# Pair order across the five sweeps: diagonal blocks of the next sweep pulled into the last row of the current one, with scratch operands and a new accumulator assignment

A Trainium2 kernel in raw Bass, reviewed for correctness before it was run.

## The reference

~~~python
import numpy as np
import jax
import jax.numpy as jnp
def _softmax(x, axis=-1):
    return jax.nn.softmax(x, axis=axis)
def _gelu(x):
    return jax.nn.gelu(x, approximate=True)
def _silu(x):
    return jax.nn.silu(x)
def _sigmoid(x):
    return jax.nn.sigmoid(x)
def _layernorm(x, axis=-1, eps=1e-5):
    m = jnp.mean(x, axis=axis, keepdims=True)
    v = jnp.var(x, axis=axis, keepdims=True)
    return (x - m) / jnp.sqrt(v + eps)
def _scatter_add(tgt, idx, src, axis=0):
    return tgt.at[idx].add(src)
def _segment_sum(src, seg, n):
    return jax.ops.segment_sum(src, seg, n)
kernel_name = 'mk_adj_resnorm_d4_adj_64_e7ca5b'
def setup_inputs(seed: int = 0):
    np.random.seed(seed)
    _w = jnp.asarray
    def _rec_inputs():
        import jax
        import jax.numpy as jnp
        _gk = jax.random.key(seed)
        x = -0.000929 + 1 * jax.random.normal(jax.random.fold_in(_gk, 1), (8192, 64), jnp.float32)
        _a = jax.random.bernoulli(jax.random.fold_in(_gk, 2), 0.00195312, (8192, 8192))
        _a = jnp.logical_or(_a, jnp.eye(8192, dtype=bool))
        _af = _a.astype(jnp.float32)
        _af = _af * jax.random.uniform(jax.random.fold_in(_gk, 3), (8192, 8192), jnp.float32, 0.05, 1)
        adj = _af
        return x, adj
    x, adj = _rec_inputs()
    def _L0_gnn_setup():
        import jax, jax.numpy as jnp
        import numpy as np
        N, D, H = (16384, 64, 256)
        GAIN = 0.2
        key = jax.random.key(seed)
        ks = jax.random.split(key, 6)
        X = jax.random.normal(ks[0], (N, D), dtype=jnp.float32)
        t = jax.random.uniform(ks[1], (1,), dtype=jnp.float32)
        Wt = jax.random.uniform(ks[2], (N, N), dtype=jnp.float32)
        B = GAIN * jnp.eye(D, dtype=jnp.float32) + 0.01 * jax.random.normal(ks[3], (D, D), dtype=jnp.float32)
        W1 = jax.random.normal(ks[4], (D + 1, H), dtype=jnp.float32) * (1.0 / np.sqrt(D + 1))
        b1 = jnp.zeros((H,), dtype=jnp.float32)
        W2 = jax.random.normal(ks[5], (H, D), dtype=jnp.float32) * (1.0 / np.sqrt(H))
        b2 = jnp.zeros((D,), dtype=jnp.float32)
        return {'X': X, 't': t, 'Wt': Wt, 'B': B, 'W1': W1, 'b1': b1, 'W2': W2, 'b2': b2}
    _L0_gnn_all = _L0_gnn_setup()
    _L0_gnn_in = {k: v for k, v in _L0_gnn_all.items() if k in ('t', 'B', 'W1', 'b1', 'W2', 'b2', )}
    del _L0_gnn_all
    def _L1_gnn_setup():
        import jax, jax.numpy as jnp
        import numpy as np
        N, F_IN, F_OUT, K = (16384, 64, 64, 3)
        key = jax.random.key(seed)
        k1, k2, k3, k4 = jax.random.split(key, 4)
        x = jax.random.normal(k1, (N, F_IN), dtype=jnp.float32)
        L_tilde = jax.random.normal(k2, (N, N), dtype=jnp.float32) / np.float32(np.sqrt(N))
        stdv = 1.0 / np.sqrt(F_OUT)
        weights = jax.random.uniform(k3, (K + 1, F_IN, F_OUT), dtype=jnp.float32, minval=-stdv, maxval=stdv)
        bias = jax.random.uniform(k4, (F_OUT,), dtype=jnp.float32, minval=-stdv, maxval=stdv)
        return {'x': x, 'L_tilde': L_tilde, 'weights': weights, 'bias': bias}
    _L1_gnn_all = _L1_gnn_setup()
    _L1_gnn_in = {k: v for k, v in _L1_gnn_all.items() if k in ('weights', 'bias', )}
    del _L1_gnn_all
    def _L2_gnn_setup():
        import jax, jax.numpy as jnp
        import numpy as np
        N, D_IN, D_OUT = (16384, 64, 64)
        AVG_DEG = 32.0
        L2_EPS = 1e-12
        key = jax.random.key(seed)
        kx, ka, kw, kb = jax.random.split(key, 4)
        X = jax.random.normal(kx, (N, D_IN), dtype=jnp.float32)
        adj = (jax.random.uniform(ka, (N, N)) < AVG_DEG / N).astype(jnp.float32)
        bound = 1.0 / np.sqrt(2 * D_IN)
        W = jax.random.uniform(kw, (2 * D_IN, D_OUT), dtype=jnp.float32, minval=-bound, maxval=bound)
        b = jax.random.uniform(kb, (D_OUT,), dtype=jnp.float32, minval=-bound, maxval=bound)
        return {'X': X, 'adj': adj, 'W': W, 'b': b}
    _L2_gnn_all = _L2_gnn_setup()
    _L2_gnn_in = {k: v for k, v in _L2_gnn_all.items() if k in ('W', 'b', )}
    del _L2_gnn_all
    def _L3_gnn_setup():
        import jax, jax.numpy as jnp
        import numpy as np
        N, D_IN, D_OUT = (8192, 64, 64)
        MAX_NEIGH = 100
        DECAY = 0.5
        key = jax.random.key(seed)
        k1, k2, k3, k4 = jax.random.split(key, 4)
        stdv = 1.0 / np.sqrt(D_OUT)
        inputs = {'input': jax.random.normal(k1, (N, D_IN), dtype=jnp.float32), 'adj': jax.random.randint(k2, (N, N), 0, 2).astype(jnp.float32), 'weight': jax.random.uniform(k3, (D_IN, D_OUT), minval=-stdv, maxval=stdv, dtype=jnp.float32), 'bias': jax.random.uniform(k4, (D_OUT,), minval=-stdv, maxval=stdv, dtype=jnp.float32)}
        return inputs
    _L3_gnn_all = _L3_gnn_setup()
    _L3_gnn_in = {k: v for k, v in _L3_gnn_all.items() if k in ('weight', 'bias', )}
    del _L3_gnn_all
    return {
        "x": x,
        "adj": adj,
        "L0_gnn_t": _L0_gnn_in["t"],
        "L0_gnn_B": _L0_gnn_in["B"],
        "L0_gnn_W1": _L0_gnn_in["W1"],
        "L0_gnn_b1": _L0_gnn_in["b1"],
        "L0_gnn_W2": _L0_gnn_in["W2"],
        "L0_gnn_b2": _L0_gnn_in["b2"],
        "L1_gnn_weights": _L1_gnn_in["weights"],
        "L1_gnn_bias": _L1_gnn_in["bias"],
        "L2_gnn_W": _L2_gnn_in["W"],
        "L2_gnn_b": _L2_gnn_in["b"],
        "L3_gnn_weight": _L3_gnn_in["weight"],
        "L3_gnn_bias": _L3_gnn_in["bias"],
    }
def reference(x, adj, L0_gnn_t, L0_gnn_B, L0_gnn_W1, L0_gnn_b1, L0_gnn_W2, L0_gnn_b2, L1_gnn_weights, L1_gnn_bias, L2_gnn_W, L2_gnn_b, L3_gnn_weight, L3_gnn_bias):
    import jax
    import jax.numpy as jnp
    def _L0_gnn_ref(X, t, Wt, B, W1, b1, W2, b2):
        import jax, jax.numpy as jnp
        import numpy as np
        N, D, H = (16384, 64, 256)
        GAIN = 0.2
        n = X.shape[0]
        tcol = jnp.broadcast_to(t.reshape(1, 1), (n, 1))
        h = jnp.tanh(jnp.concatenate([X, tcol], axis=1) @ W1 + b1)
        u_intra = h @ W2 + b2
        XB = X @ B.T
        u_comm = Wt @ XB - jnp.sum(Wt, axis=1, keepdims=True) * XB
        return u_intra + u_comm
    def _L1_gnn_ref(x, L_tilde, weights, bias):
        import jax, jax.numpy as jnp
        import numpy as np
        N, F_IN, F_OUT, K = (16384, 64, 64, 3)
        T_prev = x
        out = T_prev @ weights[0]
        T_curr = L_tilde @ x
        out = out + T_curr @ weights[1]
        for k in range(2, K + 1):
            T_next = 2.0 * (L_tilde @ T_curr) - T_prev
            out = out + T_next @ weights[k]
            T_prev, T_curr = (T_curr, T_next)
        return out + bias
    def _L2_gnn_ref(X, adj, W, b):
        import jax, jax.numpy as jnp
        import numpy as np
        N, D_IN, D_OUT = (16384, 64, 64)
        AVG_DEG = 32.0
        L2_EPS = 1e-12
        deg = jnp.clip(jnp.sum(adj, axis=1, keepdims=True) + 1.0, 1.0, None)
        h_neigh = (adj @ X + X) / deg
        concat = jnp.concatenate([X, h_neigh], axis=1)
        z = concat @ W + b
        out = jax.nn.relu(z)
        norm = jnp.linalg.norm(out, axis=1, keepdims=True)
        return out / jnp.maximum(norm, L2_EPS)
    def _L3_gnn_ref(input, adj, weight, bias):
        import jax, jax.numpy as jnp
        import numpy as np
        N, D_IN, D_OUT = (8192, 64, 64)
        MAX_NEIGH = 100
        DECAY = 0.5
        support = input @ weight
        mask = (adj != 0).astype(support.dtype)
        rank = jnp.cumsum(mask, axis=1)
        deg = rank[:, -1:]
        k = jnp.minimum(deg, float(MAX_NEIGH))
        pos = rank - (deg - k)
        w = mask * jnp.where(pos > 0, DECAY ** (k - pos), 0.0)
        out = w @ support + bias
        return out
    x = _layernorm(x + _L0_gnn_ref(x, L0_gnn_t, adj, L0_gnn_B, L0_gnn_W1, L0_gnn_b1, L0_gnn_W2, L0_gnn_b2), axis=-1)
    x = _layernorm(x + _L1_gnn_ref(x, adj, L1_gnn_weights, L1_gnn_bias), axis=-1)
    x = _layernorm(x + _L2_gnn_ref(x, adj, L2_gnn_W, L2_gnn_b), axis=-1)
    x = _layernorm(x + _L3_gnn_ref(x, adj, L3_gnn_weight, L3_gnn_bias), axis=-1)
    return x
_drawn_inputs = setup_inputs
def setup_inputs(seed=0):
    import zlib
    import numpy as np
    out = dict(_drawn_inputs(seed))
    spreads = {'L0_gnn_b1': (0.0, 0.1), 'L0_gnn_b2': (0.0, 0.1)}
    factors = {'L1_gnn_bias': 64.0, 'L2_gnn_b': 5.873}
    for name, (base, spread) in spreads.items():
        noise = np.random.default_rng([zlib.crc32(name.encode()), seed]).standard_normal(out[name].shape)
        drawn = base * np.exp(spread * noise) if base else spread * noise
        out[name] = jnp.asarray(drawn.astype(out[name].dtype))
    for name, factor in factors.items():
        out[name] = (out[name] * factor).astype(out[name].dtype)
    return out
~~~

## The kernel before

This version passed the check below.

Parts that the change does not touch are left out, as marked.

~~~python
import math
from collections import namedtuple
import concourse.bass as bass
from concourse import mybir
from concourse.alu_op_type import AluOpType as ALU
Pair = namedtuple("Pair", "c k r kind I J pr opens closes first_of_block")
def block_of(k, r, NB):
    return NB - 1 - r if k % 2 else r
def sweep_groups(k, NB):
    blocks = [block_of(k, r, NB) for r in range(NB)]
    out = []
    if k == 1:
        for r in range(3):
            out += [("S", r, blocks[r:])] + ([("P", r, blocks[:r])] if r else [])
        order = ("P3 P3 S3 P3 S3 S3 P4 S3 S3 P4 P4 S4 P4 S4 P5 S4 P5 S4 P5 P5 S5 P5 S5 P6 P6 S5 "
                 "P6 P6 P6 P6 S6 P7 P7 P7 S6 P7 P7 P7 P7 S7")
        left = {f"P{r}": blocks[:r] for r in range(3, NB)} | {f"S{r}": blocks[r:] for r in range(3, NB)}
        for name in order.split():
            out.append((name[0], int(name[1:]), left[name][:1]))
            left[name] = left[name][1:]
        assert not any(left.values())
        return out
    if k < 5:
        order = "D2 D1 D0 D3 D4 P1 D5 P2 D6 P3 D7 P4 P5 P6 P7"
    else:
        order = "D2 D1 D0 D3 D4 P1 D5 P2 P3 D6 P4 D7 P5 P6 P7"
    for name in order.split():
        r = int(name[1:])
        out.append((name[0], r, [blocks[r]] if name[0] == "D" else blocks[:r]))
    return out
def graph_layers(nc, at, x_cols, t_col, b_t, w1, w1_t, b1_c, w2, bias_rows, l1_w, l2_w, l3_w,
                 ident, rank_mats, pick, out):
    f32, f32r, bf16 = mybir.dt.float32, mybir.dt.float32r, mybir.dt.bfloat16
    ACT = mybir.ActivationFunctionType
    AX = mybir.AxisListType.X
    P = 128
    D = x_cols.shape[0]
    N = x_cols.shape[1]
    BLK = 1024
    NB = N // BLK
    G = N // P
    Q = BLK // P
    NP = 4
    NR = 7
    NH = 2
    NW = 4
    HALF = 512
    HID = w1.shape[1]
    HC = HID // P
    EPS = 1e-5
    L2_EPS = 1e-12
    CUT = 100
    MARK = 256
    LN2 = math.log(2.0)
    SCALE = float(2 ** (127 - CUT))
    at_off = [nc.sbuf_base]
    def place(name, shape, dt, at_byte=None):
        size = 2 if dt == bf16 else 4
        for n in shape[1:]:
            size *= n
        off = (at_off[0] + 31) // 32 * 32 if at_byte is None else at_byte
        if at_byte is None:
            at_off[0] = off + size
        return nc.alloc_sbuf_tensor_at(name, shape, dt, offset=off), off
    T, T_at = place("T", [P, G, 2, 2, D], f32r)
    XF, _ = place("XF", [P, G, 2, 2, D], f32, T_at)
    SV, SV_at = place("SV", [P, N], f32)
    O, _ = place("O", [P, G, D], f32)
    raw, raw_at = place("raw", [P, NR, 2, BLK], f32)
    lo, _ = place("lo", [P, NR, 2, BLK], f32r, raw_at)
    hi, _ = place("hi", [P, NH, 2, BLK], f32r)
    UT, UT_at = place("UT", [P, BLK], f32)
    TT, _ = place("TT", [D, BLK], f32, UT_at)
    OT, _ = place("OT", [P, BLK], f32, UT_at)
    ST1, GS_at = place("ST1", [P, Q, 2, D], f32)
    ST = [place("ST0", [P, Q, 2, D], f32, UT_at)[0], ST1]
    TX, _ = place("TX", [D + 1, BLK], f32, GS_at)
    hT, hT_at = place("hT", [P, HC, BLK], f32)
    xr, _ = place("xr", [P, Q, D], f32, hT_at)
    sq, _ = place("sq", [P, Q, D], f32, hT_at + 4 * Q * D)
    xo, _ = place("xo", [P, Q, D], f32, hT_at + 8 * Q * D)
    l1w_sb, _ = place("l1w_sb", [P, 4, D], f32, hT_at)
    rank_f, _ = place("rank_f", [P, 2, P], f32, hT_at + 16 * D)
    w1_sb, w1_at = place("w1_sb", [P, HID], f32)
    w1_lo, _ = place("w1_lo", [P, HID], f32r, w1_at)
    w2_sb, _ = place("w2_sb", [P, HC, D], f32)
    cx, _ = place("cx", [D, 2 * D], f32)
    hb_sb, _ = place("hb_sb", [P, 3, HC], f32)
    eye, _ = place("eye", [P, P], f32)
    pick1, _ = place("pick1", [P, D + 1], f32)
    comb2, _ = place("comb2", [P, 2 * D], f32)
    comb3, _ = place("comb3", [P, 2 * D], f32)
    comb4, _ = place("comb4", [P, D], f32)
    w02, _ = place("w02", [D, D], f32)
    l2w_sb, l2w_at = place("l2w_sb", [D + 1, 2 * D], f32)
    l2wb, _ = place("l2wb", [P, D], f32)
    l3w_sb, _ = place("l3w_sb", [D, D], f32)
    XS, _ = place("XS", [P, BLK], f32r, GS_at)
    w1_hi, _ = place("w1_hi", [P, HID], f32r, l2w_at)
    assert 4 * HID <= 4 * (2 * D + D + D)
    both, _ = place("both", [P, D], f32)
    rank_b, _ = place("rank_b", [P, 2, P], bf16)
    bias, _ = place("bias", [P, 4, D], f32)
    RS, _ = place("RS", [P, G], f32)
    RD, _ = place("RD", [P, G], f32)
    st1, _ = place("st1", [P, Q], f32)
    st2, _ = place("st2", [P, Q], f32)
    st3, _ = place("st3", [P, Q], f32)
    w_bias, _ = place("w_bias", [P, 1], f32)
    spare, _ = place("spare", [P, 1], f32)
    S, _ = place("S", [P, G, 2 * D], f32r, SV_at)
    block_bytes = Q * 4 * D * 4
    M, _ = place("M", [P, Q, BLK], bf16, T_at + 6 * block_bytes)
    Wf, _ = place("Wf", [P, NW, BLK], f32r, T_at + 4 * block_bytes)
    assert at_off[0] <= nc.sbuf_usable_end, (at_off, nc.sbuf_usable_end)
    sem = nc.alloc_semaphore
    raw_in = [sem(f"raw_in{s}") for s in range(NR)]
    hi_done, lo_done = sem("hi_done"), sem("lo_done")
    hi_used, pair_done = sem("hi_used"), sem("pair_done")
    sv_act, sv_dve = sem("sv_act"), sem("sv_dve")
    ut_act, ut_dve = sem("ut_act"), sem("ut_dve")
# ... lines 122 to 127 left out
    shi_done, s_done = sem("shi_done"), sem("s_done")
    st_done = sem("st_done")
    relu_done, sq_done, cen_done, keep_done = sem("relu_done"), sem("sq_done"), sem("cen_done"), sem("keep_done")
    xb_done, th_done, cx_ready, c_cx = sem("xb_done"), sem("th_done"), sem("cx_ready"), sem("c_cx")
    dve_chain, pool_chain = sem("dve_chain"), sem("pool_chain")
    c_x, c_bias = [sem(f"c_x{b}") for b in range(NB)], sem("c_bias")
    intra_done, t_low = sem("intra_done"), sem("t_low")
    c_hid, c_rest, c_w, c_late = sem("c_hid"), sem("c_rest"), sem("c_w"), sem("c_late")
    z_done, vh_done, xb_sum_done = sem("z_done"), sem("vh_done"), sem("xb_sum_done")
    xh_done, xs_done = sem("xh_done"), sem("xs_done")
    pool_ready, const_ready = sem("pool_ready"), sem("const_ready")
    half = [sem(f"half{h}") for h in range(2)]
    rank_done, wt_done, weigh_done = sem("rank_done"), sem("wt_done"), sem("weigh_done")
    ot_done, rows_done, rows_used = sem("ot_done"), sem("rows_done"), sem("rows_used")
    out_ready, out_all, out_last = sem("out_ready"), sem("out_all"), sem("out_last")
    ACC = [nc.alloc_psum_tensor(f"ACC{a}", [P, BLK], f32) for a in range(2)]
    PSF = nc.alloc_psum_tensor("PSF", [P, Q, P], f32)
    PST = nc.alloc_psum_tensor("PST", [P, BLK], f32)[:]
    PSF_flat = PSF[:].rearrange("p q n -> p (q n)")
    def ph(slot):
        return slice(D * slot, D * slot + D)
    def u_slot(k):
        return (k - 1) % 2
    def v_of(k):
        return 1 - u_slot(k)
    def cols(I):
        return slice(I * BLK, (I + 1) * BLK)
    def gs(I):
        return slice(I * Q, (I + 1) * Q)
    pairs, acc_of, group_end, row_end, group_order = [], {}, {}, {}, []
    turn = 0
    for k in range(1, 6):
        for kind, r, blocks in sweep_groups(k, NB):
            whole = [J for other, row, piece in sweep_groups(k, NB) if (other, row) == (kind, r) for J in piece]
            if (k, kind, r) not in acc_of:
                acc_of[k, kind, r] = turn % 2
                turn += 1
                group_order.append((k, kind, r))
            for J in blocks:
                for pr in range(NP):
                    pairs.append(Pair(len(pairs), k, r, kind, block_of(k, r, NB), J, pr,
                                      J == whole[0] and pr == 0, J == whole[-1] and pr == NP - 1, pr == 0))
            group_end[k, kind, r] = row_end[k, r] = pairs[-1].c
    n_pairs = len(pairs)
    def two_operands(p):
        return p.kind == "P" and p.k < 5
    split_no = {}
    for p in pairs:
        if two_operands(p):
            split_no[p.c] = len(split_no)
    last_use = {(p.k, p.J): p.c for p in pairs}
    n_all = n_pairs + NB * NB * NP
    n_chunks = NB * G
    last_acc = acc_of[group_order[-1]]
    row_no = {}
    for k, kind, r in group_order:
        if group_end[k, kind, r] == row_end[k, r]:
            row_no[k, r] = len(row_no)
    v_count = {(k, block_of(k, r, NB)): n + 1 for (k, r), n in row_no.items()}
    at_c = {name: {} for name in ("PE", "DVE", "ACT")}
    def due(engine, c, step, k, r):
        at_c[engine].setdefault(c, []).append((step, k, r))
    due("DVE", 8, "consts", 1, 0)
    due("DVE", group_end[4, "D", 1], "one", 4, 0)
    for b in range(1, NB):
        due("PE", (b - 1) * NP, "xb", 0, b)
        due("ACT", b * NP - 2, "t_hi", 0, b)
        due("DVE", b * NP - 2, "t_init", 0, b)
    ahead = {6: 1, 7: 2}
    under_way = {r: ahead.get(r, r) for r in range(NB)}
    net_order = sorted(range(NB), key=lambda r: (under_way[r], r not in ahead))
    net_no = {r: n for n, r in enumerate(net_order)}
    for r in net_order:
        c = row_end[1, under_way[r]] - 16
        if r in ahead:
            c -= 2
            due("PE", c + 7, "intra", 1, r)
            due("DVE", c + 9, "intra", 1, r)
        elif under_way[r] in ahead.values():
            c += 9
        due("ACT", c - 4, "x_hi", 1, r)
        due("DVE", c - 3, "x_lo", 1, r)
        due("PE", c, "hid0", 1, r)
        due("ACT", c + 3, "tanh0", 1, r)
        due("PE", c + 3, "hid1", 1, r)
        due("ACT", c + 6, "tanh1", 1, r)
    for k, kind, r in group_order:
        c = group_end[k, kind, r]
        if k > 1 and kind == "D":
            due("DVE", c - NP, "st", k, r)
            if r < NB - 1:
                due("DVE", c + 2, "diag", k, r)
            due("ACT", c + 3, "diag", k, r)
        if k == 1 and c != row_end[k, r]:
            due("ACT", c + 3, "ut", k, r)
            if kind == "P":
                due("ACT", c + 3, "keep", k, r)
        if c != row_end[k, r]:
            continue
        if k == 1:
# ... lines 228 to 250 left out
        elif k < 5:
            if k == 3:
                due("DVE", c, "whole", k, r)
            if r:
                due("DVE", c + 2, "sum", k, r)
# ... lines 256 to 304 left out
            due("DVE", c + 21, "s_lo", k, r)
    for I in range(NB - 1):
        c = n_pairs + (I + 1) * NP * NB - 1
        due("DVE", c - 2, "out_z", 6, I)
        due("ACT", c + 2, "ot", 6, I)
        due("PE", c + 4, "rows", 6, I)
        due("DVE", c + 8, "out_a", 6, I)
        due("ACT", c + 6, "out_sq", 6, I)
        due("DVE", c + 10, "out_d", 6, I)
    c = n_pairs + (NB - 1) * NP * NB - 1
    due("DVE", c + 11, "out_var", 6, NB - 1)
    due("ACT", c + 9, "out_root", 6, NB - 1)
    for I in range(NB - 1):
        due("DVE", c + 14 + 2 * I, "out_scale", 6, I)
    due("DVE", n_all - 2, "out_z", 6, NB - 1)
    def steps(engine, c):
        return at_c[engine].get(c, ())
    def numbered(engine, *names):
        count = {}
        for c in sorted(at_c[engine]):
            for step, k, r in at_c[engine][c]:
                if step in names:
                    count[step, k, r] = len(count) + 1
        return count
    act_sv = numbered("ACT", "diag", "keep")
    dve_sv = numbered("DVE", "diag", "sum")
    dve_st = numbered("DVE", "st")
    squares = numbered("ACT", "z_sq", "relu", "square", "out_sq")
    d_turn = {(k, r): n for n, (k, kind, r) in enumerate(key for key in group_order if key[1] == "D")}
    d_end = {n: group_end[k, "D", r] for (k, r), n in d_turn.items()}
    act_ut = numbered("ACT", "ut", "ut_lo")
    dve_ut = numbered("DVE", "ut")
    combs = numbered("PE", "comb")
    psf_put = numbered("PE", "xb", "intra", "comb", "w02", "l3w")
    psf_got = numbered("DVE", "t_init", "intra", "fin_a", "res", "s_lo")
    assert [key[1:] for key in psf_put] == [key[1:] for key in psf_got]
    xb0 = 1
    psf_put = {key: n + xb0 for key, n in psf_put.items()}
    tps = numbered("PE", "tp")
    pst_turn = numbered("PE", "tp", "tpx")
    def sv_kept(k, I):
        return act_sv["keep", k, block_of(k, I, NB)]
    def readers(k, kind, r):
        if k == 1:
            if kind == "P":
                kept = [(sv_act, act_sv["keep", k, r])]
                return kept + [(ut_dve, dve_ut["ut", k, r]) if r < 3 else (ut_act, act_ut["ut", k, r])]
            if r < 3:
                return [(ut_act, act_ut["ut", k, r])]
            return [(ut_dve, dve_ut["ut", k, r]), (ut_act, act_ut["ut_lo", k, r])]
        if kind == "D":
            return [(sv_act, act_sv["diag", k, r])] + ([(sv_dve, dve_sv["diag", k, r])] if r < NB - 1 else [])
        return [(sv_dve, dve_sv["sum", k, r])] + ([(sv_act, act_sv["keep", k, r])] if k < 5 else [])
    held_before, holder = {}, {}
    for key in group_order:
        held_before[key] = holder.get(acc_of[key])
        holder[acc_of[key]] = key
    rank_banks = (ACC[1 - last_acc][:], ACC[last_acc][:])
    out_acc = (PST, PSF_flat)
    with nc.Block() as block:
        @block.sync
        def _(sp):
            for c in range(n_all):
                for b in range(NB):
                    if c == max(b * NP - 6, b):
                        part = cols(block_of(1, b, NB))
                        sp.dma_start(SV[0:D, part], x_cols[:, part]).then_inc(c_x[b], 16)
                if c < n_pairs:
                    I, J, pr = pairs[c].I, pairs[c].J, pairs[c].pr
                else:
                    I, o = divmod(c - n_pairs, NB * NP)
                    J, pr = divmod(NB * NP - 1 - o, NP)
                s, before = c % NR, c - NR
                if 0 <= before < n_pairs:
                    sp.wait_ge(pair_done, before + 1)
                elif before >= n_pairs:
                    sp.wait_ge(half[0], 2 * (before - n_pairs) + 2)
                    sp.wait_ge(half[1], 2 * (before - n_pairs) + 2)
                sp.dma_start(raw[:, s], at[(I * NB + J) * NP + pr].rearrange(
                    "p (s i) -> p s i", s=2)).then_inc(raw_in[s], 16)
        @block.gpsimd
        def _(pool):
# ... lines 387 to 403 left out
            for lo_p in (0, D):
                pool.dma_start(l2wb[lo_p:lo_p + D], l2_w[:, D:2 * D]).then_inc(c_late, 16)
            for dst, src in ((l2w_sb[0:D], l2_w), (l3w_sb[:], l3_w), (l2w_sb[D:D + 1, 0:D], bias_rows[0:1, 2, :])):
                pool.dma_start(dst, src).then_inc(c_late, 16)
            for I in range(NB - 1):
                pool.wait_ge(out_ready, I + 1)
                pool.dma_start(out[I], O[:, gs(I), :]).then_inc(out_all, 16)
        @block.scalar
        def _(act):
# ... lines 413 to 415 left out
            def high_part(b):
                act.wait_ge(xb_done, b + 1)
                nc.scalar.copy(T[:, gs(block_of(1, b, NB)), 0, 0, 0:D - 1], PSF[:, :, 0:D - 1]).then_inc(th_done, 1)
            def split_hi(c):
                n = split_no[c]
# ... lines 421 to 442 left out
            def step(what, k, r):
                I, u, v = block_of(k, r, NB), ph(u_slot(k)), ph(1 - u_slot(k))
                if what == "diag":
                    part = v if r < NB - 1 else slice(0, P)
                    act.wait_ge(pair_done, group_end[k, "D", r] + 1)
                    nc.scalar.copy(SV[part, cols(I)], ACC[acc_of[k, "D", r]][part, :]).then_inc(sv_act, 1)
                elif what == "ut":
                    kind, part = ("S", slice(0, P)) if r < 3 else ("P", ph(0))
                    act.wait_ge(pair_done, group_end[k, kind, r] + 1)
                    if r:
                        act.wait_ge(w_done, r)
                    nc.scalar.copy(UT[part], ACC[acc_of[k, kind, r]][part, :]).then_inc(ut_act, 1)
                elif what == "ut_lo":
                    act.wait_ge(pair_done, group_end[k, "S", r] + 1)
                    nc.scalar.copy(UT[ph(1)], ACC[acc_of[k, "S", r]][ph(1), :]).then_inc(ut_act, 1)
                elif what == "t_hi":
                    high_part(r)
# ... lines 460 to 464 left out
                elif what == "keep":
                    if k == 1:
                        act.wait_ge(pair_done, group_end[k, "P", r] + 1)
                    else:
                        act.wait_ge(comb_done, combs["comb", k, r])
                    nc.scalar.copy(SV[v, cols(I)], ACC[acc_of[k, "P", r]][v, :]).then_inc(sv_act, 1)
                elif what in ("tanh0", "tanh1"):
                    c = int(what[-1])
                    if c == 0:
                        act.wait_ge(const_ready, 1)
# ... lines 475 to 536 left out
        def _(dve):
# ... lines 538 to 545 left out
            def over_feats(col):
                return col.unsqueeze(2).broadcast_to([P, Q, D])
            def over_rows(row):
                return row.unsqueeze(1).broadcast_to([P, Q, D])
            def operand_parts(b):
                g, most = gs(block_of(1, b, NB)), slice(0, D - 1)
                dve.wait_ge(th_done, b + 1)
                copy(XF[:, g, 0, 1, most], PSF[:, :, most]).then_inc(t_init, 1)
                tt(T[:, g, 1, 0, most], PSF[:, :, most], T[:, g, 0, 0, most].bitcast(f32), ALU.subtract).then_inc(
                    t_low, 1)
            def x_itself(b):
                g = gs(block_of(1, b, NB))
                copy(RD[:, g], PSF[:, :, D - 1])
                if b == 0:
# ... lines 560 to 564 left out
            def consts():
# ... lines 566 to 581 left out
                copy(both[a1, :], eye[a1, D:2 * D])
                for a, one in ((a0, eye[a0, 0:D]), (a1, eye[a1, D:2 * D])):
                    copy(comb2[a, 0:D], one)
                    ts(comb3[a, 0:D], one, 2.0, None, ALU.mult)
                tt(comb2[:, D:2 * D], l1w_sb[:, 1, :], l1w_sb[:, 3, :], ALU.subtract)
                ts(comb3[:, D:2 * D], l1w_sb[:, 2, :], 2.0, None, ALU.mult)
# ... lines 588 to 610 left out
            def less_means():
                row_sums()
                return stt(xr[:], over_feats(st1[:]), -1.0 / D, xr[:], ALU.mult, ALU.add)
            def variance():
                link(tt(sq[:], xr[:], xr[:], ALU.mult))
# ... lines 616 to 619 left out
            def rooted():
                roots[0] += 1
                dve.wait_ge(sd_ready, roots[0])
            def scale(dst):
                rooted()
                link(nc.vector.reciprocal(st3[:], st2[:]))
                return tt(dst, xr[:], over_feats(st3[:]), ALU.mult)
            def write_v(k, I, src):
                dst = T[:, gs(I), :, 1 - u_slot(k)]
                link(copy(dst[:, :, 0], src))
                return tt(dst[:, :, 1], src, dst[:, :, 0].bitcast(f32), ALU.subtract)
            def fin_a(k, r, I):
                g, f0, f1 = gs(I), PSF[:, :, 0:D], PSF[:, :, D:2 * D]
# ... lines 633 to 651 left out
                    if r:
                        dve.wait_ge(tp_done, tps["tp", k, r - 1])
                        dve.wait_ge(keep_done, r)
                    tt(xr[:], f0, sq[:], ALU.add).then_inc(psf_free, 1)
            def fin_b(k, I):
                if k == 1:
                    scale(xr[:]).then_inc(x_done, 1)
                else:
                    link(scale(O[:, gs(I), :]))
                    write_v(k, I, O[:, gs(I), :]).then_inc(v_done, 1)
            def step(what, k, r):
                I, u = block_of(k, r, NB), ph(u_slot(k))
                g = gs(I)
                if what == "consts":
                    consts()
                elif what == "t_init":
                    operand_parts(r)
                    x_itself(r)
                elif what == "x_lo":
                    dve.wait_ge(xh_done, net_no[r] + 1)
                    tt(XS[D:2 * D], SV[0:D, cols(I)], XS[0:D].bitcast(f32), ALU.subtract).then_inc(xs_done, 1)
                elif what == "intra":
                    dve.wait_ge(intra_done, [e for e in net_order if e in ahead].index(r) + 1)
                    tt(O[:, g, :], O[:, g, :], PSF[:, :, 0:D], ALU.add).then_inc(psf_free, 1)
                    dve.wait_ge(psf_free, psf_put["intra", k, r])
                elif what == "one":
                    dve.wait_ge(pair_done, group_end[3, "D", NB - 1] + 1)
                    nc.vector.memset(TX[D:D + 1, :], 1.0)
                    dve.wait_ge(c_late, 80)
                    link(nc.vector.tensor_reduce(st3[0:D, 0:1], l3w_sb[:], AX, ALU.add))
                    stt(l3w_sb[:], st3[0:D, 0:1].broadcast_to([D, D]), -1.0 / D, l3w_sb[:], ALU.mult, ALU.add)
                elif what == "ut":
                    kind = "P" if r < 3 else "S"
                    dve.wait_ge(ut_act, act_ut["ut", k, r])
                    dve.wait_ge(pair_done, group_end[k, kind, r] + 1)
                    tt(UT[a0], UT[a0], ACC[acc_of[k, kind, r]][a0, :], ALU.add).then_inc(ut_dve, 1)
                elif what == "st":
                    dve.wait_ge(v_done, v_count[k - 1, I])
                    own = T[:, g, :, u_slot(k)].bitcast(f32)
                    if k == 3:
                        dve.wait_ge(pair_done, d_end[d_turn[k, r] - 2] + 1)
                        dst = ST[d_turn[k, r] % 2][:, :, 0]
                    else:
                        dve.wait_ge(pair_done, last_use[k - 1, I] + 1)
                        dst = XF[:, g, 0, 1 - u_slot(k)]
                    tt(dst, own[:, :, 0], own[:, :, 1], ALU.add).then_inc(st_done, 1)
                elif what == "diag":
                    dve.wait_ge(pair_done, group_end[k, "D", r] + 1)
                    dve.wait_ge(sv_act, sv_kept(k - 1, I))
                    tt(SV[u, cols(I)], SV[u, cols(I)], ACC[acc_of[k, "D", r]][u, :], ALU.add).then_inc(sv_dve, 1)
                elif what == "sum":
                    part = u if k < 5 else slice(0, P)
                    dve.wait_ge(pair_done, group_end[k, "P", r] + 1)
                    dve.wait_ge(sv_act, act_sv["diag", k, r])
                    if r < NB - 1:
                        dve.wait_ge(sv_dve, dve_sv["diag", k, r])
                    tt(SV[part, cols(I)], SV[part, cols(I)], ACC[acc_of[k, "P", r]][part, :], ALU.add).then_inc(
                        sv_dve, 1)
                elif what == "whole":
                    dve.wait_ge(v_done, v_count[1, I])
                    src = T[:, g, :, 1].bitcast(f32)
                    link(tt(xo[:], src[:, :, 0], src[:, :, 1], ALU.add))
                elif what == "xb_sum":
                    dve.wait_ge(comb_done, combs["comb", k, r])
                    copy(sq[:, :, D - 1], RD[:, g])
                    tt(sq[:, :, 0:D - 1], T[:, g, 0, 0, 0:D - 1].bitcast(f32), T[:, g, 1, 0, 0:D - 1].bitcast(f32),
# ... lines 718 to 803 left out
                    step(*args)
            out_a(NB - 1)
            dve.wait_ge(rows_used, NB)
            link(tt(sq[:], O[:, gs(NB - 1), :], O[:, gs(NB - 1), :], ALU.mult))
            out_d(NB - 1)
            out_var(gs(NB - 1))
            rooted()
            link(nc.vector.reciprocal(RD[:, gs(NB - 1)], RD[:, gs(NB - 1)]))
            out_scale(NB - 1)
        @block.tensor
        def _(pe):
            mm = nc.tensor.matmul
            def open_acc(key):
                before = held_before[key]
                if before is not None:
                    for counter, n in readers(*before):
                        pe.wait_ge(counter, n)
            def operand_there(p):
                if p.k == 1:
                    if p.r == 0:
                        pe.wait_ge(t_init, p.c // NP + 1)
                        pe.wait_ge(pool_ready, 1)
                    elif p.kind == "P":
                        pe.wait_ge(v_done, v_count[1, p.J])
                        pe.wait_ge(t_low, p.J + 1)
                elif p.kind == "D" or p.k == 5:
                    pe.wait_ge(st_done, dve_st["st", p.k, block_of(p.k, p.J, NB)])
                else:
                    pe.wait_ge(v_done, v_count[p.k, p.J])
            def multiply(p):
                if p.first_of_block:
                    operand_there(p)
                if p.opens:
                    open_acc((p.k, p.kind, p.r))
                if two_operands(p):
                    multiply_two(p)
                else:
                    multiply_one(p)
            def multiply_one(p):
                k = p.k
                acc = ACC[acc_of[k, p.kind, p.r]]
                pe.wait_ge(raw_in[p.c % NR], 16 * (p.c // NR + 1))
                for h in range(2):
                    part = slice(h * HALF, (h + 1) * HALF)
                    for s in range(2):
                        if k == 3:
                            w = ST[d_turn[k, p.r] % 2][:, 2 * p.pr + s, 0]
                        else:
                            w = XF[:, p.J * Q + 2 * p.pr + s, 0, v_of(k)]
                        ins = mm(acc[ph(s), part], w, raw[:, p.c % NR, s, part], start=p.opens, stop=p.closes)
                ins.then_inc(pair_done, 1)
            def multiply_two(p):
                acc, n = ACC[acc_of[p.k, p.kind, p.r]], split_no[p.c]
                g = p.J * Q + 2 * p.pr
                ws = [[T[:, g + s, t].rearrange("p t d -> p (t d)") for t in range(2)] for s in range(2)]
                pe.wait_ge(hi_done, n + 1)
                for s in range(2):
                    for i, w in enumerate(ws[s]):
                        for h in range(2):
                            part = slice(h * HALF, (h + 1) * HALF)
                            ins = mm(acc[:, part], w, hi[:, n % NH, s, part],
                                     start=p.opens and s == 0 and i == 0, stop=False)
                ins.then_inc(hi_used, 1)
                pe.wait_ge(lo_done, n + 1)
                for s in range(2):
                    for h in range(2):
                        part = slice(h * HALF, (h + 1) * HALF)
                        ins = mm(acc[:, part], ws[s][0], lo[:, p.c % NR, s, part], start=False, stop=p.closes and s == 1)
                ins.then_inc(pair_done, 1)
            def centred_x(b):
                I = block_of(1, b, NB)
                pe.wait_ge(cx_ready, 1)
                pe.wait_ge(c_x[b], 16)
                if b:
                    pe.wait_ge(psf_free, psf_put["xb", 0, b] - 1)
                for q in range(Q):
                    last = mm(PSF[:, q, :], SV[0:D, I * BLK + q * P:I * BLK + (q + 1) * P], cx[:], start=True, stop=True)
                last.then_inc(xb_done, 1)
            def transpose(dst, src):
                for q in range(Q):
                    last = mm(dst[0:D, q * P:(q + 1) * P], src[:, q, :], eye[:], start=True, stop=True)
                return last
            def pst_free(what, r):
                for (name, k, row), n in pst_turn.items():
                    if n == pst_turn[what, 5, r] - 1:
                        if name == "tp":
                            pe.wait_ge(tt_done, tps[name, k, row])
                        else:
                            pe.wait_ge(tx_done, row + 1)
            def step(what, k, r):
                I = block_of(k, r, NB)
                qs = [slice(I * BLK + q * P, I * BLK + (q + 1) * P) for q in range(Q)]
                if what in ("hid0", "hid1"):
                    c = int(what[-1])
                    if c == 0:
                        pe.wait_ge(const_ready, 1)
# ... lines 900 to 906 left out
                    for i, w in enumerate((w1_hi, w1_lo)):
                        for h in range(2):
                            part = slice(h * HALF, (h + 1) * HALF)
                            last = mm(PST[:, part], w[:, c * P:(c + 1) * P], XS[:, part], start=i == 0, stop=i == 1)
                    last.then_inc(h_done, 1)
                elif what == "xb":
                    centred_x(r)
                elif what == "intra":
                    pe.wait_ge(tanh_done, 2 * net_no[r] + 2)
                    pe.wait_ge(psf_free, psf_put["intra", k, r] - 1)
                    for q in range(Q):
                        for c in range(HC):
                            last = mm(PSF[:, q, 0:D], hT[:, c, q * P:(q + 1) * P], w2_sb[:, c, :], start=c == 0,
                                      stop=c == HC - 1)
                    last.then_inc(intra_done, 1)
                elif what == "comb":
                    if k == 1:
                        if r not in ahead:
                            pe.wait_ge(tanh_done, 2 * net_no[r] + 2)
                        if r == 0 or r >= 3:
                            pe.wait_ge(ut_act, act_ut["ut_lo" if r else "ut", k, r])
                        if r:
# ... lines 929 to 936 left out
                    for q in range(Q):
                        if k == 1:
                            part = slice(q * P, (q + 1) * P)
                            last = mm(PSF[:, q, 0:D + 1], UT[:, part], pick1[:], start=True, stop=r in ahead)
                            for c in () if r in ahead else range(HC):
                                last = mm(PSF[:, q, 0:D], hT[:, c, part], w2_sb[:, c, :], start=False,
                                          stop=c == HC - 1)
                        elif k < 4:
                            last = mm(PSF[:, q, :], SV[:, qs[q]], (comb2, comb3)[k - 2][:], start=True, stop=True)
                        elif k == 4:
                            last = mm(PSF[:, q, 0:D], SV[:, qs[q]], comb4[:], start=True, stop=True)
                        else:
                            mm(PSF[:, q, :], TX[:, q * P:(q + 1) * P], l2w_sb[:], start=True, stop=False)
                            last = mm(PSF[:, q, D:2 * D], SV[:, qs[q]], l2wb[:], start=False, stop=True)
                    last.then_inc(comb_done, 1)
                elif what == "tp":
                    pe.wait_ge(x_done, tps["tp", k, r])
                    if k == 1 and r:
                        pe.wait_ge(tt_done, r)
                    if (k, r) == (5, NB - 1):
# ... lines 957 to 962 left out
                elif what in ("w02", "l3w"):
                    pe.wait_ge(tt_done, tps["tp", k, r])
                    pe.wait_ge(psf_free, psf_put[what, k, r] - 1)
                    for q in range(Q):
                        last = mm(PSF[:, q, 0:D], TT[:, q * P:(q + 1) * P], (w02 if what == "w02" else l3w_sb)[:],
                                  start=True, stop=True)
                    last.then_inc(w_done, 1)
                elif what == "tpx":
                    pe.wait_ge(v_done, v_count[4, I])
# ... lines 972 to 975 left out
            def rank(m):
# ... lines 977 to 983 left out
                for i, (mat, slot, h) in enumerate(terms):
                    part = slice(h * HALF, (h + 1) * HALF)
                    ins = mm(rank_banks[m % 2][:, part], rank_b[:, mat, :], M[:, slot, part], start=i < 2,
                             stop=i >= len(terms) - 2)
                ins.then_inc(rank_done, 1)
            def weigh(m):
                I, o = divmod(m, G)
                g = G - 1 - o
                if I == 0 and o % Q == 0:
                    pe.wait_ge(s_done, o // Q + 1)
                if o == 0 and I >= 2:
                    pe.wait_ge(rows_used, I - 1)
                pe.wait_ge(wt_done, m + 1)
# ... lines 997 to 1000 left out
            def rows_out(I):
                pe.wait_ge(ot_done, I + 1)
                for q in range(Q):
                    last = mm(out_acc[I % 2][:, q * D:(q + 1) * D], OT[:, q * P:(q + 1) * P], both[:],
                              start=True, stop=True)
                last.then_inc(rows_done, 1)
            centred_x(0)
            for p in pairs:
                multiply(p)
                for args in steps("PE", p.c):
# ... lines 1011 to 1026 left out
_INS = ["at", "x_cols", "t_col", "b_t", "w1", "w1_t", "b1_c", "w2", "bias_rows", "l1_w", "l2_w",
        "l3_w", "ident", "rank_mats", "pick"]
def lay_out(x, adj, L0_gnn_t, L0_gnn_B, L0_gnn_W1, L0_gnn_b1, L0_gnn_W2, L0_gnn_b2, L1_gnn_weights,
            L1_gnn_bias, L2_gnn_W, L2_gnn_b, L3_gnn_weight, L3_gnn_bias):
    import numpy as np
    P, BLK = 128, 1024
    c = np.ascontiguousarray
    x, adj = np.asarray(x), np.asarray(adj)
    N, D = x.shape
    NB, Q = N // BLK, BLK // P
    w1 = np.asarray(L0_gnn_W1)
    HID = w1.shape[1]
# ... lines 1039 to 1042 left out
    pick[D - 1, D] = pick[P - 1, D] = 1
    return {
        "at": c(adj.reshape(NB, BLK, NB, 4, Q // 4, P).transpose(0, 2, 3, 5, 4, 1)).reshape(
            NB * NB * 4, P, (Q // 4) * BLK),
# ... lines 1047 to 1062 left out
def build(nc, arrays, N, D):
    args = [nc.dram_tensor(f"in_{n}", arrays[n].shape, mybir.dt.float32, kind="ExternalInput").ap() for n in _INS]
    out = nc.dram_tensor("out_0", (N // 1024, 128, 8, D), mybir.dt.float32, kind="ExternalOutput").ap()
    graph_layers(nc, *args, out)
def kernel(**inputs):
# ... lines 1068 to 1071 left out
    N, D = inputs["x"].shape
    nc = bacc.Bacc("TRN2", target_bir_lowering=False, num_devices=1)
    build(nc, arrays, N, D)
    r = run_bass_kernel_spmd(nc, [{f"in_{n}": a for n, a in arrays.items()}], core_ids=[0])
    return np.ascontiguousarray(np.asarray(r.results[0]["out_0"]).transpose(0, 2, 1, 3)).reshape(N, D)
~~~

## The change

The change builds one global list of groups instead of one list per sweep. The diagonal groups D2 and D1 of sweep k+1 can then run in the middle of the long P7 group of sweep k, and D3 and D4 cover the finish of row 7 ahead of D0. The operand slots of those two blocks are still read by sweep k, so in sweeps 2, 4 and 5 their fp32 operands go to two scratch tiles, EX0 and EX1. Sweep 5 writes the regular copy afterwards through `late_st`. Each of the two PSUM accumulators goes to whichever group can open it, so P7 stays open while the early diagonals run.

~~~diff
--- before.py
+++ after.py
@@ -5,29 +5,35 @@
 from concourse.alu_op_type import AluOpType as ALU
 Pair = namedtuple("Pair", "c k r kind I J pr opens closes first_of_block")
 def block_of(k, r, NB):
     return NB - 1 - r if k % 2 else r
-def sweep_groups(k, NB):
-    blocks = [block_of(k, r, NB) for r in range(NB)]
+def all_groups(NB):
     out = []
-    if k == 1:
-        for r in range(3):
-            out += [("S", r, blocks[r:])] + ([("P", r, blocks[:r])] if r else [])
-        order = ("P3 P3 S3 P3 S3 S3 P4 S3 S3 P4 P4 S4 P4 S4 P5 S4 P5 S4 P5 P5 S5 P5 S5 P6 P6 S5 "
-                 "P6 P6 P6 P6 S6 P7 P7 P7 S6 P7 P7 P7 P7 S7")
-        left = {f"P{r}": blocks[:r] for r in range(3, NB)} | {f"S{r}": blocks[r:] for r in range(3, NB)}
+    for k in range(1, 6):
+        blocks = [block_of(k, r, NB) for r in range(NB)]
+        if k == 1:
+            for r in range(3):
+                out += [(1, "S", r, blocks[r:])] + ([(1, "P", r, blocks[:r])] if r else [])
+            order = ("P3 P3 S3 P3 S3 S3 P4 S3 S3 P4 P4 S4 P4 S4 P5 S4 P5 S4 P5 P5 S5 P5 S5 P6 P6 S5 "
+                     "P6 P6 P6 P6 S6 P7 P7 P7 S6 P7 P7 N2 P7 P7 N1 S7")
+        else:
+            order = "D3 D4 D0 D5 D6 " + ("P1 P2 P3 D7" if k < 4 else "P1 D7 P2 P3") + " P4 P5 P6"
+            order += " P7 P7 N2 P7 P7 N1 P7 P7 P7" if k < 5 else " P7"
+        left = {}
+        if k == 1 or k < 5:
+            left["P7"] = blocks[:NB - 1]
+        if k == 1:
+            left |= {f"P{r}": blocks[:r] for r in range(3, NB)} | {f"S{r}": blocks[r:] for r in range(3, NB)}
         for name in order.split():
-            out.append((name[0], int(name[1:]), left[name][:1]))
-            left[name] = left[name][1:]
+            kind, r = name[0], int(name[1:])
+            if kind == "N":
+                out.append((k + 1, "D", r, [block_of(k + 1, r, NB)]))
+            elif name in left:
+                out.append((k, kind, r, left[name][:1]))
+                left[name] = left[name][1:]
+            else:
+                out.append((k, kind, r, [blocks[r]] if kind == "D" else blocks[:r]))
         assert not any(left.values())
-        return out
-    if k < 5:
-        order = "D2 D1 D0 D3 D4 P1 D5 P2 D6 P3 D7 P4 P5 P6 P7"
-    else:
-        order = "D2 D1 D0 D3 D4 P1 D5 P2 P3 D6 P4 D7 P5 P6 P7"
-    for name in order.split():
-        r = int(name[1:])
-        out.append((name[0], r, [blocks[r]] if name[0] == "D" else blocks[:r]))
     return out
 def graph_layers(nc, at, x_cols, t_col, b_t, w1, w1_t, b1_c, w2, bias_rows, l1_w, l2_w, l3_w,
                  ident, rank_mats, pick, out):
     f32, f32r, bf16 = mybir.dt.float32, mybir.dt.float32r, mybir.dt.bfloat16
@@ -78,8 +84,9 @@
     hT, hT_at = place("hT", [P, HC, BLK], f32)
     xr, _ = place("xr", [P, Q, D], f32, hT_at)
     sq, _ = place("sq", [P, Q, D], f32, hT_at + 4 * Q * D)
     xo, _ = place("xo", [P, Q, D], f32, hT_at + 8 * Q * D)
+    EX = (place("EX0", [P, Q, D], f32, hT_at + 12 * Q * D)[0], place("EX1", [P, Q, D], f32, GS_at)[0])
     l1w_sb, _ = place("l1w_sb", [P, 4, D], f32, hT_at)
     rank_f, _ = place("rank_f", [P, 2, P], f32, hT_at + 16 * D)
     w1_sb, w1_at = place("w1_sb", [P, HID], f32)
     w1_lo, _ = place("w1_lo", [P, HID], f32r, w1_at)
@@ -154,29 +161,37 @@
         return slice(I * BLK, (I + 1) * BLK)
     def gs(I):
         return slice(I * Q, (I + 1) * Q)
     pairs, acc_of, group_end, row_end, group_order = [], {}, {}, {}, []
-    turn = 0
-    for k in range(1, 6):
-        for kind, r, blocks in sweep_groups(k, NB):
-            whole = [J for other, row, piece in sweep_groups(k, NB) if (other, row) == (kind, r) for J in piece]
-            if (k, kind, r) not in acc_of:
-                acc_of[k, kind, r] = turn % 2
-                turn += 1
-                group_order.append((k, kind, r))
-            for J in blocks:
-                for pr in range(NP):
-                    pairs.append(Pair(len(pairs), k, r, kind, block_of(k, r, NB), J, pr,
-                                      J == whole[0] and pr == 0, J == whole[-1] and pr == NP - 1, pr == 0))
-            group_end[k, kind, r] = row_end[k, r] = pairs[-1].c
+    whole = {}
+    for k, kind, r, blocks in all_groups(NB):
+        whole[k, kind, r] = whole.get((k, kind, r), []) + blocks
+    last, open_in = 1, {}
+    for k, kind, r, blocks in all_groups(NB):
+        key, own = (k, kind, r), whole[k, kind, r]
+        if key not in acc_of:
+            last = 1 - last if 1 - last not in open_in else last
+            assert last not in open_in
+            acc_of[key], open_in[last] = last, key
+            group_order.append(key)
+        for J in blocks:
+            for pr in range(NP):
+                pairs.append(Pair(len(pairs), k, r, kind, block_of(k, r, NB), J, pr,
+                                  J == own[0] and pr == 0, J == own[-1] and pr == NP - 1, pr == 0))
+        if blocks[-1] == own[-1]:
+            del open_in[acc_of[key]]
+        group_end[key] = pairs[-1].c
+        if kind != "D" or r == 0:
+            row_end[k, r] = pairs[-1].c
     n_pairs = len(pairs)
     def two_operands(p):
         return p.kind == "P" and p.k < 5
     split_no = {}
     for p in pairs:
         if two_operands(p):
             split_no[p.c] = len(split_no)
     last_use = {(p.k, p.J): p.c for p in pairs}
+    crossing = {(k, r): 2 - r for k in (2, 4, 5) for r in (2, 1)}
     n_all = n_pairs + NB * NB * NP
     n_chunks = NB * G
     last_acc = acc_of[group_order[-1]]
     row_no = {}
@@ -187,9 +202,11 @@
     at_c = {name: {} for name in ("PE", "DVE", "ACT")}
     def due(engine, c, step, k, r):
         at_c[engine].setdefault(c, []).append((step, k, r))
     due("DVE", 8, "consts", 1, 0)
-    due("DVE", group_end[4, "D", 1], "one", 4, 0)
+    due("DVE", group_end[5, "D", 0] - NP, "one", 5, 0)
+    for r in (2, 1):
+        due("DVE", group_end[5, "D", 3] - NP + 2 - r, "late_st", 5, r)
     for b in range(1, NB):
         due("PE", (b - 1) * NP, "xb", 0, b)
         due("ACT", b * NP - 2, "t_hi", 0, b)
         due("DVE", b * NP - 2, "t_init", 0, b)
@@ -327,9 +344,9 @@
                     count[step, k, r] = len(count) + 1
         return count
     act_sv = numbered("ACT", "diag", "keep")
     dve_sv = numbered("DVE", "diag", "sum")
-    dve_st = numbered("DVE", "st")
+    dve_st = numbered("DVE", "st", "late_st")
     squares = numbered("ACT", "z_sq", "relu", "square", "out_sq")
     d_turn = {(k, r): n for n, (k, kind, r) in enumerate(key for key in group_order if key[1] == "D")}
     d_end = {n: group_end[k, "D", r] for (k, r), n in d_turn.items()}
     act_ut = numbered("ACT", "ut", "ut_lo")
@@ -674,9 +691,9 @@
                     dve.wait_ge(intra_done, [e for e in net_order if e in ahead].index(r) + 1)
                     tt(O[:, g, :], O[:, g, :], PSF[:, :, 0:D], ALU.add).then_inc(psf_free, 1)
                     dve.wait_ge(psf_free, psf_put["intra", k, r])
                 elif what == "one":
-                    dve.wait_ge(pair_done, group_end[3, "D", NB - 1] + 1)
+                    dve.wait_ge(pair_done, group_end[5, "D", 1] + 1)
                     nc.vector.memset(TX[D:D + 1, :], 1.0)
                     dve.wait_ge(c_late, 80)
                     link(nc.vector.tensor_reduce(st3[0:D, 0:1], l3w_sb[:], AX, ALU.add))
                     stt(l3w_sb[:], st3[0:D, 0:1].broadcast_to([D, D]), -1.0 / D, l3w_sb[:], ALU.mult, ALU.add)
@@ -684,12 +701,18 @@
                     kind = "P" if r < 3 else "S"
                     dve.wait_ge(ut_act, act_ut["ut", k, r])
                     dve.wait_ge(pair_done, group_end[k, kind, r] + 1)
                     tt(UT[a0], UT[a0], ACC[acc_of[k, kind, r]][a0, :], ALU.add).then_inc(ut_dve, 1)
-                elif what == "st":
+                elif what in ("st", "late_st"):
                     dve.wait_ge(v_done, v_count[k - 1, I])
                     own = T[:, g, :, u_slot(k)].bitcast(f32)
-                    if k == 3:
+                    if what == "st" and (k, r) in crossing:
+                        if k > 2:
+                            dve.wait_ge(pair_done, group_end[3, "D", NB - 1] + 1)
+                        if k == 5:
+                            dve.wait_ge(pair_done, group_end[4, "D", r] + 1)
+                        dst = EX[crossing[k, r]][:]
+                    elif k == 3:
                         dve.wait_ge(pair_done, d_end[d_turn[k, r] - 2] + 1)
                         dst = ST[d_turn[k, r] % 2][:, :, 0]
                     else:
                         dve.wait_ge(pair_done, last_use[k - 1, I] + 1)
@@ -826,9 +849,11 @@
                     elif p.kind == "P":
                         pe.wait_ge(v_done, v_count[1, p.J])
                         pe.wait_ge(t_low, p.J + 1)
                 elif p.kind == "D" or p.k == 5:
-                    pe.wait_ge(st_done, dve_st["st", p.k, block_of(p.k, p.J, NB)])
+                    r = block_of(p.k, p.J, NB)
+                    late = p.kind == "P" and (p.k, r) in crossing
+                    pe.wait_ge(st_done, dve_st["late_st" if late else "st", p.k, r])
                 else:
                     pe.wait_ge(v_done, v_count[p.k, p.J])
             def multiply(p):
                 if p.first_of_block:
@@ -847,8 +872,10 @@
                     part = slice(h * HALF, (h + 1) * HALF)
                     for s in range(2):
                         if k == 3:
                             w = ST[d_turn[k, p.r] % 2][:, 2 * p.pr + s, 0]
+                        elif p.kind == "D" and (k, p.r) in crossing:
+                            w = EX[crossing[k, p.r]][:, 2 * p.pr + s]
                         else:
                             w = XF[:, p.J * Q + 2 * p.pr + s, 0, v_of(k)]
                         ins = mm(acc[ph(s), part], w, raw[:, p.c % NR, s, part], start=p.opens, stop=p.closes)
                 ins.then_inc(pair_done, 1)
~~~

## The check

The check is the build for the chip, then a run in the instruction-level simulator with its race detector on. The run must end, and the outputs must be finite and agree with the reference within bounds. The ways it can end:

A. it passes
B. a data race: two accesses to the same memory (SBUF, PSUM or DRAM) that nothing orders, a PSUM bank conflict among them
C. a semaphore race: a wait that different increments can meet, or an increment or clear that is not ordered with a wait and can change what the wait sees
D. deadlock or hang: instructions wait on each other for ever, whether the build finds the cycle, the simulator stops, or the run times out
E. NaN or inf turns up in an output or on the way
F. wrong values: finite, but they differ from the reference by more than the check allows
G. a read of memory that was never written or still holds another tile's data, or an access out of bounds
H. the build refuses the kernel: no space, an operand or instruction that the hardware rules do not allow, or a check of the builder such as low-precision accumulation
I. the chip stops the program with an error

## The review, before the run

**Scratch EX0** lies at `hT_at + 12 * Q * D`, bytes 6144 to 8191 of hT, clear of xr, sq and xo. The last net row is 5, because `ahead` moves rows 6 and 7 early. The DVE must have finished row (1,5), and so waited for its comb, before st(2,2). Safe.

**Scratch EX1** shares bytes with XS, ST1 and TX.
- XS was last read by the net of row 5.
- ST1 is covered by the wait on `group_end[3, "D", NB - 1]`.
- TX row D is covered by the moved "one" step, which waits for `group_end[5, "D", 1]`. It sits just before st(5,0) in the same DVE slot, so PE sees it through `st_done`.
- Reuse between k=4 and k=5 waits for `group_end[4, "D", r]`. Safe.

**st_done counts.** `numbered("DVE", "st", "late_st")` follows DVE program order. late_st(5,2) and late_st(5,1) wait for `last_use[4, I]`, pairs E-4 and E with E the end of sweep 4. Neither wait is circular. P groups of sweep 5 wait for the late copy, D groups for EX. Safe.

**SV.** The early ACT "diag" overwrites the half that comb(k,5) or comb(k,6) read. ACT has already run "keep" for that row, which waits for `comb_done`. The DVE diag waits for `sv_kept`. Safe. `write_v` for rows 1 and 2 no longer follows an st that waited for `last_use`, but its comb comes later on PE. Safe.

**Sweep 1.** N2 takes accumulator 0 after S6, and N1 takes accumulator 1 right after P7. For k=1, "keep" waits only for `pair_done`. "ut" needs `w_done` 7, and PE reaches N1 at the same distance after row 6, 21 pairs, at which the old code reached D2. Safe.

**Accumulators from sweep 2 on.** This place deserves the least trust. The rule is `last = 1 - last if 1 - last not in open_in else last`.
- In sweep 2, P6 gets 0, P7 gets 1 and stays open, and N2 gets 0.
- At N1, accumulator 1 is still open, so `last` stays 0.
- P7 then closes. D3 of sweep 3 computes 1 - 0 = 1, the accumulator P7 has just filled.

Sweep 1 has 66 blocks (264 pairs) and sweep 2 has 36 (144 pairs). P7 therefore ends at pair 407 and D3 opens at pair 408 with nothing between.

`open_acc` makes PE wait for readers(2,"P",7): the DVE "sum" and, since k<5, the ACT "keep". For k>1, keep starts with `act.wait_ge(comb_done, combs["comb", k, r])`, so it needs comb(2,7). PE itself issues comb(2,7), as a step after a pair at or beyond row_end.

The offset of comb is in omitted lines. The DVE sum it needs is due at `c + 2`, so comb is almost surely due at c+1 or later, after pair 408 or beyond. PE would then stand before pair 408 waiting for keep, keep waits for comb, and comb stands behind pair 408 in PE's own stream.

The old order had D2 on the other accumulator and D1 on P7's, so PE passed four more pairs before it needed keep. Any comb offset from 0 to 4 worked there; only 0 works now. The same meeting of P7 and D3 recurs after sweeps 3 and 4.

**Second tight place.** In sweeps 2 and 3, `P1 P2 P3 D7` needs v(k,1) at row_end+5, where it was +9. With `NH = 2`, ACT and DVE can reach only about row_end+6 while PE stalls, so the finish of row 1 must be due by then.

**N2 for k>=2** opens P6's accumulator 8 pairs after P6, which suits a comb offset of up to 8.

**Other.** The `psf_put`/`psf_got` assert meets a new 16-pair row gap in sweep 5, which looks consistent. Shapes and dtypes of EX match the XF operands. No numerics change.

Chances: A 7%, B 3%, C 1%, D 83%, E 1%, F 1%, G 1%, H 2%, I 1%.
Forecast: D

## The result

The version deadlocked.

~~~text
DeadlockException: Deadlock detected!
simulate(): machine quiescent with 13 timeline(s) still parked — deadlock:
  core 0 I-16186: parked on SemWait { wait: SyncWait { sync_type: semaphore, id: 111, ant_name: Some("sv_act"), wait_mode: sem_ge_imm, wait_value: Some(24), wait_reg: None }, receive_overhead_ns: 12 }
  core 0 I-2555: parked on SemWait { wait: SyncWait { sync_type: semaphore, id: 173, ant_name: Some("out_ready"), wait_mode: sem_ge_imm, wait_value: Some(1), wait_reg: None }, receive_overhead_ns: 8 }
  core 0 I-3700: parked on SemWait { wait: SyncWait { sync_type: semaphore, id: 115, ant_name: Some("comb_done"), wait_mode: sem_ge_imm, wait_value: Some(16), wait_reg: None }, receive_overhead_ns: 8 }
  core 0 I-3702: parked on DeviceAcquire { device: Engine { engine: Activation, component: WAIT_STAGE }, role: OTHER, parts: DeviceParts { mask: 65535, mode: 0 } }
  core 0 I-3704: parked on DeviceAcquire { device: Engine { engine: Activation, component: WAIT_STAGE }, role: OTHER, parts: DeviceParts { mask: 65535, mode: 0 } }
  core 0 I-3706: parked on DeviceAcquire { device: Engine { engine: Activation, component: WAIT_STAGE }, role: OTHER, parts: DeviceParts { mask: 65535, mode: 0 } }
  core 0 I-3708: parked on DeviceAcquire { device: Engine { engine: Activation, component: WAIT_STAGE }, role: OTHER, parts: DeviceParts { mask: 65535, mode: 0 } }
  core 0 I-3711: parked on DeviceAcquire { device: Engine { engine: Activation, component: WAIT_STAGE }, role: OTHER, parts: DeviceParts { mask: 65535, mode: 0 } }
  core 0 I-7317: parked on SemWait { wait: SyncWait { sync_type: semaphore, id: 115, ant_name: Some("comb_done"), wait_mode: sem_ge_imm, wait_value: Some(16), wait_reg: None }, receive_overhead_ns: 7 }
  core 0 I-7319: parked on DeviceAcquire { device: Engine { engine: DVE, component: WAIT_STAGE }, role: OTHER, parts: DeviceParts { mask: 65535, mode: 0 } }
  core 0 I-7320: parked on DeviceAcquire { device: Engine { engine: DVE, component: WAIT_STAGE }, role: OTHER, parts: DeviceParts { mask: 65535, mode: 0 } }
  core 0 I-7322: parked on DeviceAcquire { device: Engine { engine: DVE, component: WAIT_STAGE }, role: OTHER, parts: DeviceParts { mask: 65535, mode: 0 } }
  core 0 I-934: parked on SemWait { wait: SyncWait { sync_type: semaphore, id: 110, ant_name: Some("pair_done"), wait_mode: sem_ge_imm, wait_value: Some(409), wait_reg: None }, receive_overhead_ns: 0 }
  Core 0: PE waits for ACT, ACT waits for PE.
[cut]
~~~

## The repair

A later version passed the same check. Against the failing version:

~~~diff
--- before.py
+++ after.py
@@ -159,32 +159,32 @@
         return 1 - u_slot(k)
     def cols(I):
         return slice(I * BLK, (I + 1) * BLK)
     def gs(I):
         return slice(I * Q, (I + 1) * Q)
     pairs, acc_of, group_end, row_end, group_order = [], {}, {}, {}, []
     whole = {}
     for k, kind, r, blocks in all_groups(NB):
         whole[k, kind, r] = whole.get((k, kind, r), []) + blocks
-    last, open_in = 1, {}
+    open_in, ended_in = {}, {0: -2, 1: -1}
     for k, kind, r, blocks in all_groups(NB):
         key, own = (k, kind, r), whole[k, kind, r]
         if key not in acc_of:
-            last = 1 - last if 1 - last not in open_in else last
-            assert last not in open_in
-            acc_of[key], open_in[last] = last, key
+            a = min((b for b in range(2) if b not in open_in), key=lambda b: ended_in[b])
+            acc_of[key], open_in[a] = a, key
             group_order.append(key)
         for J in blocks:
             for pr in range(NP):
                 pairs.append(Pair(len(pairs), k, r, kind, block_of(k, r, NB), J, pr,
                                   J == own[0] and pr == 0, J == own[-1] and pr == NP - 1, pr == 0))
         if blocks[-1] == own[-1]:
             del open_in[acc_of[key]]
+            ended_in[acc_of[key]] = pairs[-1].c
         group_end[key] = pairs[-1].c
         if kind != "D" or r == 0:
             row_end[k, r] = pairs[-1].c
     n_pairs = len(pairs)
     def two_operands(p):
         return p.kind == "P" and p.k < 5
     split_no = {}
     for p in pairs:
         if two_operands(p):
~~~

## Which parts matter

Each of these was run through the same check:

- the repair without its part at lines 182 to 182 (from `group_end[key] = pairs[-1].c`) of the failing version: deadlocked, as before

## Why

**The lines.** The failing version picks the accumulator with `last = 1 - last if 1 - last not in open_in else last`. That is strict alternation until a group finds the other accumulator open.

In sweep 2, P6 gets 0 and P7 gets 1. P7 stays open while sweep 3's early diagonals run. N2 gets 0. At N1 accumulator 1 is still open, so N1 gets 0 again and `last` stays 0. P7 then closes, and the next group, D3 of sweep 3, computes 1 - 0 = 1. That is the accumulator P7 has just filled.

**The counts.** Sweep 1 holds 66 blocks, or 264 pairs, and sweep 2 holds 36 blocks, or 144 pairs. P7 of sweep 2 therefore ends at pair 407, and D3 opens at pair 408.

- `combs` numbers eight rows of sweep 1 and eight of sweep 2, so comb (2,7) is `comb_done` 16.
- `act_sv` numbers 7 keeps of sweep 1, 8 diags and 7 keeps of sweep 2, and the early diags (3,2) and (3,1) before keep (2,7). Keep (2,7) is therefore `sv_act` 24.
- `pair_done` 409 is SP's `before + 1` with `before` = 408.

All three values stand in the tool's message.

**The order.** In PE's stream, `open_acc` for pair 408 comes first and comb (2,7) stands behind it. The wait on "sum" (2,7) is first in the list from `readers` and has been met. PE parks on `sv_act` 24.

In ACT's stream, keep (2,7) begins with `act.wait_ge(comb_done, combs["comb", k, r])` and increments `sv_act` only after that. PE waits for ACT's keep. ACT waits for PE's comb, which lies behind PE's own wait. SP, DVE and Pool are parked as a consequence.

The offset of comb is in omitted lines. The stop shows it comes after pair 408 has opened. In the repaired order D4 opens P7's accumulator at pair 412 and the run passes. The comb is therefore due after one of pairs 408 to 411, if the repair shown is the whole difference.

**The repair.** `a = min((b for b in range(2) if b not in open_in), key=lambda b: ended_in[b])` takes the free accumulator whose group ended longest ago. `ended_in[acc_of[key]] = pairs[-1].c` keeps that record.

At D3, N1's accumulator ended at pair 395 and P7's at 407, so D3 goes to N1's. The readers of N1's group are "diag" steps, which do not need comb (2,7). PE passes four more pairs and issues comb before D4 needs keep. This removes the cycle; no wait was dropped to quiet the tool.

The run of parts leaves out the recording line and deadlocks. `ended_in` then stays {0: -2, 1: -1}, and the choice becomes "0 whenever 0 is free". Every P group of sweep 2 from P2 on would then reopen the accumulator that was in use just before it. That run's message is not shown, so where it stops is not settled.

The starting values -2 and -1 only make the first group take 0. The dropped assert is no part of the cure, since `min` of an empty sequence would also fail at build. The repair also moves N1 of sweep 1 to accumulator 0, which this stop did not require, since sweep 1 had passed.

`EX`, `late_st` and the moved "one" are unchanged in the later version that passed, so they are not the fault.

## On a chip

The chip would hang too: the cycle lies in the PE and ACT instruction streams and their semaphores, not in a rule of the checker. The Trainium skill, "Debugging Trainium Hangs", gives an unsatisfiable set of semaphore waits as a cause of kernel hangs, and its TensorE page says matmuls start and complete in program order, so comb cannot overtake the matmuls of pair 408, which stand behind the parked wait. No chip run is shown.

## The review in hindsight

The review named the fault and its letter. The deciding step was to run the accumulator rule by hand through P6, P7, N2, N1 and D3, where N1's forced repeat leaves `last` at 0 and sends D3 to P7's accumulator at pair 408. It then followed `readers` to keep, and keep to a comb that PE itself issues later. The tool's `sv_act` 24, `comb_done` 16 and `pair_done` 409 match that chain.

The offset of comb was inferred ("almost surely due at c+1 or later"), since the line that sets it is left out. The review said so and gave the range that had worked before, 0 to 4. The result and the repair narrow this to 1 to 4.

The second tight place, `P1 P2 P3 D7`, was stated as a condition. The repaired version keeps that order and passes, so it does no harm there.

## What to carry to other kernels

When groups are reordered over a pair of accumulators, recompute the assignment by hand wherever one group stays open across others. Alternation loses its spacing after a forced repeat, and the next group can land on the accumulator that has just closed. For each reopening, list the readers that must finish and check that none of them waits for work which the opening engine issues later in its own stream. Choosing the free accumulator that closed longest ago restored the spacing here.
